# A change to a kernel

A Trainium2 kernel in raw Bass. Each change is traced through the code before it is run; then its result is given, and at the end why.

## The inputs

From the reference program:

~~~python
kernel_name = 'mk_xattn_ffn_d2_seqx_r8_f35d84'
~~~

The reference program's inputs, by name, type and shape:

~~~text
x: float32 [32, 128, 128]
ctx_1024: float32 [32, 77, 128]
L0_xattn_Wq: float32 [128, 128]
L0_xattn_bq: float32 [128]
L0_xattn_Wk: float32 [128, 128]
L0_xattn_bk: float32 [128]
L0_xattn_Wv: float32 [128, 128]
L0_xattn_bv: float32 [128]
L0_xattn_Wo: float32 [128, 128]
L0_xattn_bo: float32 [128]
L0_ffn_Wg: float32 [128, 16]
L0_ffn_w1: float32 [16, 128, 512]
L0_ffn_w2: float32 [16, 512, 128]
L1_ffn_W_up: float32 [512, 128]
L1_ffn_W_down: float32 [128, 512]
L1_ffn_W_q: float32 [512, 128]
L1_ffn_keys: float32 [4, 64, 2, 64]
L1_ffn_down_embed: float32 [512, 128]
L1_ffn_up_embed: float32 [512, 128]
~~~

## The kernel

This version passes the check below. Parts that the changes do not touch are left out, as marked.

~~~python
from contextlib import ExitStack
import numpy as np
import concourse.bass as bass
from concourse import mybir
F32 = mybir.dt.float32
BF16 = mybir.dt.bfloat16
U32 = mybir.dt.uint32
ALU = mybir.AluOpType
ACT = mybir.ActivationFunctionType
AXX = mybir.AxisListType.X
P = 128
D = 128
NT = 32
BT = 4
TT = 2 * BT
NB = NT // BT
NI = NB // 2
TK = 77
HEADS_A = 16
DH = D // HEADS_A
KJ = TK // HEADS_A
KA = KJ * HEADS_A
NE = 16
CAP = NT * P // NE
F = 512
FC = F // P
NBUF = 4
HP = 4
NK = 64
TOP = 8
PE_N = 512
XI = PE_N // NK
LATE = 4
SUMS = TOP + (TOP - 1) * LATE
DENSE = XI * NK
WIDE = DENSE + SUMS
HD = 1
EPS = 1e-5
MASKED = -1e30
DUMP = NT * P
class Steps:
    def __init__(self, eng, sem):
        self.eng, self.sem, self.n = eng, sem, 0
    def turn(self):
        self.eng.sem_clear(self.sem)
        self.n = 0
    def mark(self, ins):
        ins.then_inc(self.sem, 1)
        self.n += 1
        return self.n
    def need(self, n):
        self.eng.wait_ge(self.sem, n)
    def __call__(self, ins):
        self.need(self.mark(ins))
def program(nc, a):
    with ExitStack() as ctx:
        def sb(name, shape, dt=F32):
            return ctx.enter_context(nc.sbuf_tensor(f"{name}_sb", shape, dt))
        def sem(name):
            return ctx.enter_context(nc.semaphore(name))
        bank = [ctx.enter_context(nc.psum_tensor(f"bank{n}", [P, 512], F32)) for n in range(8)]
        two = range(2)
# ... lines 63 to 67 left out
        before = sb("before", [P, P], BF16)
# ... lines 69 to 91 left out
        wg = sb("wg", [P, NE])
        w_up_t = sb("w_up_t", [P, F])
        w_down_t = sb("w_down_t", [P, FC, D])
        down_t = sb("down_t", [P, PE_N])
        up_e = sb("up_e", [P, FC, D])
        wq1 = sb("wq1", [P, HP, D])
        keys1 = sb("keys1", [P, HP, NK])
# ... lines 99 to 131 left out
        w1 = [sb(f"w1_{b}", [P, F]) for b in range(NBUF)]
        w2 = [sb(f"w2_{b}", [P, FC, D]) for b in range(NBUF)]
        made_row = [sb(f"made_row{p}", [P, BT], U32) for p in two]
        yg = [sb(f"yg{p}", [P, BT, D]) for p in two]
# ... lines 136 to 142 left out
        picked = [sb(f"picked{p}", [P, HP, WIDE]) for p in two]
        xt = [sb(f"xt{p}", [P, P]) for p in two]
        h1 = [sb(f"h1{p}", [P, FC, P]) for p in two]
        near = [sb(f"near{p}", [P, HP, 3 * TOP]) for p in two]
        pair = [sb(f"pair{p}", [P, HP, SUMS]) for p in two]
        best = [sb(f"best{p}", [P, HP, TOP]) for p in two]
        bexp = [sb(f"bexp{p}", [P, HP, TOP]) for p in two]
        bsum = [sb(f"bsum{p}", [P, HP]) for p in two]
        w_t = [sb(f"w_t{p}", [P, FC, P]) for p in two]
        wts_kv, wts_a, wts_d, wts_z, ctx_in = map(sem, "wts_kv wts_a wts_d wts_z ctx_in".split())
        held = sem("held")
# ... lines 154 to 171 left out
        (x2_ready, cstat2_ready, crstd2_ready, cstat3_ready, crstd3_ready, cxn_ready, cxnt_mm, cxnt_ready, csc_mm, cmax_ready, cexp_ready, cpt_mm,
         cpt_ready, co_mm, x3_ready) = map(sem, (
            "x2_ready cstat2_ready crstd2_ready cstat3_ready crstd3_ready cxn_ready cxnt_mm cxnt_ready csc_mm cmax_ready cexp_ready cpt_mm "
            "cpt_ready co_mm x3_ready").split())
        (down_mm, xt3_mm, xt3_ready, cxh_ready, sim_mm, sim_ready, score_mm, up_mm, h1_ready, near_ready, vv_ready,
         best_ready, bexp_ready, norm_ready, pp_ready, picked_ready, weighed, silu_ready, tail_ready, wt_mm,
         out_mm, x4_ready) = map(sem, (
            "down_mm xt3_mm xt3_ready cxh_ready sim_mm sim_ready score_mm up_mm h1_ready near_ready vv_ready "
            "best_ready bexp_ready norm_ready pp_ready picked_ready weighed silu_ready tail_ready wt_mm "
            "out_mm x4_ready").split())
        xt_in = [sem(f"xt_in{p}") for p in two]
        wt_ready = [sem(f"wt_ready{p}") for p in two]
        def sims(p):
            return bank[4 * p + 1][:, :].rearrange("p (s h k) -> p s h k", s=2, h=HP)
        def top_y(p):
            return sims(p)[:, 0][:, :, 0:TOP]
        def most(p):
            return sims(p)[:, 0][:, :, TOP]
        stored = [sem(f"stored{p}") for p in two]
        block = ctx.enter_context(nc.Block())
        def load_expert(eng, e, b):
            eng.dma_start(w1[b][:, :], a["w1"][bass.ds(e, 1), :, :].rearrange("o m f -> m (o f)")).then_inc(w_in[b], 16)
            eng.dma_start(w2[b][:, :, :], a["w2"][bass.ds(e, 1), :, :].rearrange("o (c f) m -> f (o c) m", c=FC)
                          ).then_inc(w_in[b], 16)
        x_rows = a["x"].rearrange("b t d -> t b d")
        out_rows = a["out"].rearrange("b t d -> t b d")
        def begin(eng, sems, by=1):
            for s in sems:
                eng.sem_inc(s, by)
        def hold(eng, s, value):
            eng.wait_ge(s, value)
            eng.sem_inc(held, 1)
        @block.sync
        def _(sp):
            begin(sp, (*x_in, *xe_in, *y_out, *xt_in), 16)
            def load_blocks(i):
                for p in two:
                    sp.wait_ge(x_in[p], 16 + 32 * i)
                    sp.dma_start(x_all[:, bass.ds(i * TT + p * BT, BT), :],
                                 x_rows[:, bass.ds(i * TT + p * BT, BT), :]).then_inc(x_in[p], 16)
                    sp.dma_start(ctx_t[:, bass.ds(i * TT + p * BT, BT), :],
                                 a["ctx_t"][:, bass.ds(i * TT + p * BT, BT), :]).then_inc(x_in[p], 16)
            load_blocks(0)
            load_blocks(1)
            sp.dma_start(wq1[:, :, :], a["w_q"].rearrange("(c q) d -> q c d", q=P)).then_inc(wts_z, 16)
            sp.dma_start(keys1[:, :, :], a["keys"]).then_inc(wts_z, 16)
            for b in range(NBUF):
                load_expert(sp, b, b)
            sp.dma_start(ctx_nat[:, :, :], a["ctx"].rearrange("b k d -> k b d")).then_inc(ctx_in, 16)
            for t, src in ((w_up_t[:, :], a["w_up_t"]), (w_down_t[:, :, :], a["w_down_t"].rearrange("(c i) d -> i c d", c=FC)),
                           (down_t[:, :], a["down_t"]), (up_e[:, :, :], a["up_e"].rearrange("(c i) d -> i c d", c=FC))):
                sp.dma_start(t, src).then_inc(wts_d, 16)
            with sp.Fori(2, NI) as i:
                load_blocks(i)
            for p in two:
                sp.wait_ge(scattered[p], 16 * BT * NI)
            def load_slots(i, b):
                sp.wait_ge(xe_in[b], 16 + 16 * i)
                sp.dma_start(xe[b][:, :, :],
                             a["slots"][bass.ds(i * NBUF * CAP + b * CAP, CAP), :].rearrange("(s p) d -> p s d", p=P)
                             ).then_inc(xe_in[b], 16)
            def experts(i, more):
                for b in range(NBUF):
                    if more:
                        sp.wait_ge(xet_mm, 1 + NBUF * i + b + 1)
                        load_slots(i + 1, b)
                    sp.wait_ge(y_ready, 1 + NBUF * i + b + 1)
                    sp.dma_start(a["made"][bass.ds(i * NBUF * CAP + b * CAP, CAP), :].rearrange("(s p) d -> p s d", p=P),
                                 ye[b % 2][:, :, :]).then_inc(y_out[b % 2], 16)
                    if more:
                        load_expert(sp, i * NBUF + NBUF + b, b)
            for b in range(NBUF):
                load_slots(0, b)
            with sp.Fori(0, NE // NBUF - 1) as i:
                experts(i, True)
            experts(NE // NBUF - 1, False)
            def load_d(i):
                for p in two:
                    sp.wait_ge(up_mm, 1 + 2 * i)
                    sp.wait_ge(xt_in[p], 16 + 16 * i)
                    sp.dma_start(xt[p][:, :], x3_t[:, bass.ds(i * 2 + p, 1), :].rearrange("d o t -> d (o t)")
                                 ).then_inc(xt_in[p], 16)
            def store_d(i):
                for p in two:
                    sp.wait_ge(x4_ready, 1 + 2 * i + p + 1)
                    sp.dma_start(out_rows[:, bass.ds(i * 2 + p, 1), :],
                                 x_all[:, bass.ds(i * 2 + p, 1), :]).then_inc(stored[p], 16)
            sp.wait_ge(xt3_ready, 1 + 2)
            load_d(0)
            load_d(1)
            sp.wait_ge(xt3_ready, 1 + NB)
            with sp.Fori(2, NT // 2) as i:
                load_d(i)
                store_d(i - 2)
            store_d(NT // 2 - 2)
            store_d(NT // 2 - 1)
            for p in two:
                sp.wait_ge(stored[p], 16 * (NT // 2))
        @block.gpsimd
        def _(pool):
# ... lines 272 to 296 left out
            def root(ready, dst, src, less_mean, bias, done):
                pool.wait_ge(*ready)
                step(pool.tensor_tensor(dst, src, minus_half[:, :], ALU.pow))
                pool.tensor_tensor(bias, less_mean, dst, ALU.mult).then_inc(done, 1)
            def roots1(i):
                root((stat1_ready, i + 1), rstd[:, :], ve[:, :], nm[:, :], nb[:, :], rstd1_ready)
            def roots2(i):
                root((stat2_ready, i + 1), rstd2[:, :], ve2[:, :], nm2[:, :], nb2[:, :], rstd2_ready)
            def scatters(j):
                hold(pool, rows_ready, j + 1)
                for p in two:
                    for t in range(BT):
                        pool.indirect_dma_start(out=a["slots"], out_offset=bass.IndirectOffsetOnAxis(
                            ap=scatter_row[:, p * BT + t:p * BT + t + 1], axis=0), in_=xh[p][:, t, :], in_offset=None
                        ).then_inc(scattered[p], 16)
            def release(j):
                for p in two:
                    pool.wait_ge(scattered[p], 16 * BT * j + 16 * BT)
                pool.sem_inc(xh_free, 1)
# ... lines 316 to 333 left out
            for p in two:
                pool.wait_ge(y_out[p], 16 + 16 * (NE // 2))
            def gathers(i, p, first=False):
                if not first:
                    pool.wait_ge(x2_ready, 2 * i + p)
                pool.tensor_copy(made_row[p][:, :], gather_row[:, bass.ds(i * TT + p * BT, BT)]).then_inc(made_row_ready, 1)
# ... lines 340 to 345 left out
            def roots_c2(i):
                root((cstat2_ready, i + 1), rstd[:, :], ve[:, :], nm[:, :], nb[:, :], crstd2_ready)
            def roots_c3(i):
                root((cstat3_ready, i + 1), rstd2[:, :], ve2[:, :], nm2[:, :], nb2[:, :], crstd3_ready)
# ... lines 350 to 363 left out
            def sums(i, p):
                pool.wait_ge(near_ready, 2 * i + p + 1)
                pool.tensor_tensor(vv[p][:, :, 0:DENSE].rearrange("p h (i j) -> p h i j", i=XI),
                                   near[p][:, :, 2 * TOP:3 * TOP].unsqueeze(3).broadcast_to([P, HP, XI, NK]),
                                   sim_y[p][:, :, :].unsqueeze(2).broadcast_to([P, HP, XI, NK]),
                                   ALU.add).then_inc(vv_ready, 1)
            def weigh(i, p):
                pool.wait_ge(pp_ready, 2 * i + p + 1)
                pool.wait_ge(picked_ready, 1 + 2 * i + p + 1)
                pool.tensor_tensor(pp[p][:, :, :], pp[p][:, :, :], picked[p][:, :, :], ALU.mult).then_inc(weighed, 1)
            with pool.Fori(0, NT // 2) as i:
# ... lines 375 to 379 left out
        def _(act):
            begin(act, (*wt_ready, at_ready, xet_ready, cpt_ready, h1_ready, xt3_ready))
            for t, name in ((wk_t, "wk_t"), (wv_t, "wv_t")):
                act.dma_start(t[:, :], a[name]).then_inc(wts_kv, 16)
# ... lines 384 to 389 left out
            def copy(done, dst, src):
                act.activation(dst, src, ACT.Copy).then_inc(done, 1)
            def normalise(i, p, dst, scale, bias, done):
                for t in range(BT):
                    ins = act.activation(dst[:, t, :], x_all[:, bass.ds(i * TT + p * BT + t, 1), :].rearrange("p o d -> p (o d)"),
                                         ACT.Identity, bias=bias[:, p * BT + t:p * BT + t + 1], scale=scale[:, p * BT + t:p * BT + t + 1])
                ins.then_inc(done, 1)
            def tokens(i):
                act.wait_ge(rstd1_ready, i + 1)
                for p in two:
                    normalise(i, p, xn[p], rstd, nb, xn_ready)
            def turn(i, j, more):
                if i is not None:
                    for p in two:
                        act.wait_ge(xnt_mm, 2 * i + p + 1)
                        copy(xnt_ready, xn_t[p][:, :, :], bank[4 * p + 2][:, :].rearrange("p (b t) -> p b t", b=BT))
                    for p in two:
                        act.wait_ge(g_mm, 2 * i + p + 1)
                        act.activation(gk[p][:, :, :], bank[4 * p + 1][:, 0:BT * KA].rearrange("p (b k) -> p b k", b=BT), ACT.Copy)
                        copy(g_ready, ck[p][:, :, :], bank[4 * p + 1][0:1, BT * KA:2 * BT * KA].rearrange("p (b k) -> p b k", b=BT))
                if j is not None:
                    act.wait_ge(xh_free, 1 + j)
                    act.wait_ge(rstd2_ready, j + 1)
                    for p in two:
                        normalise(j, p, xh[p], rstd2, nb2, xh_ready)
                if i is not None:
                    for p in two:
                        act.wait_ge(shift_ready, 2 * i + p + 1)
                        act.activation(attn[p][:, :, :], attn[p][:, :, :], ACT.Exp, scale=DH ** -0.5).then_inc(exp_ready, 1)
                if j is not None:
                    for p in two:
                        act.wait_ge(xht_mm, 2 * j + p + 1)
                        copy(xht_ready, xh_t[p], bank[4 * p + 2][:, :].rearrange("p (b t) -> p b t", b=BT))
                if i is not None:
                    for p in two:
                        act.wait_ge(at_mm, 2 * i + p + 1)
                        copy(at_ready, attn_t[p][:, :, :], bank[4 * p + 3][0:KA, :].rearrange("p (b t) -> p b t", b=BT))
                if j is not None:
                    act.wait_ge(lshift_ready, j + 1)
                    act.activation(lexp[:, :, :], lexp[:, :, :], ACT.Exp).then_inc(lexp_ready, 1)
                if more:
                    tokens(i + 1)
            tokens(0)
            turn(0, None, True)
            with act.Fori(1, NI - 1) as i:
                turn(i, i - 1, True)
            turn(NI - 1, NI - 2, False)
            turn(None, NI - 1, False)
            with act.Fori(0, NE // NBUF) as i:
                def slots_out(b):
                    act.wait_ge(h_mm, 1 + NBUF * i + max(b - 1, 0))
                    act.wait_ge(xet_mm, 1 + NBUF * i + b + 1)
                    copy(xet_ready, xe_t[b % 2][:, :], bank[b % 2][:, 0:CAP])
                def relu_lo(b):
                    act.wait_ge(y_mm, 1 + NBUF * i + max(b - 1, 0))
                    act.wait_ge(h_mm, 1 + NBUF * i + b + 1)
                    act.activation(he[b % 2][:, 0:2, :], bank[2 + 2 * (b % 2)][:, :].rearrange("p (c s) -> p c s", c=2),
                                   ACT.Relu).then_inc(h_lo, 1)
# ... lines 448 to 453 left out
            def tokens(i):
                act.wait_ge(crstd2_ready, i + 1)
                for p in two:
                    normalise(i, p, xn[p], rstd, nb, cxn_ready)
            def last_tokens_out(j):
                for p in two:
                    act.wait_ge(xt3_mm, 2 * j + p + 1)
                    copy(xt3_ready, x3_t[:, bass.ds(j * TT + p * BT, BT), :],
                         bank[4 * p][:, :].rearrange("p (b t) -> p b t", b=BT))
            def turn(i, j, more):
                if i is not None:
                    for p in two:
                        act.wait_ge(cxnt_mm, 2 * i + p + 1)
                        copy(cxnt_ready, xn_t[p][:, :, :], bank[4 * p][:, :].rearrange("p (b t) -> p b t", b=BT))
                if i is not None:
                    for p in two:
                        act.wait_ge(cmax_ready, 2 * i + p + 1)
                        for t in range(BT):
                            ins = act.activation(sc[p][:, t, :], sc[p][:, t, :], ACT.Exp, bias=cmax[p][:, t:t + 1],
                                                 accum_out=csum[p][:, t:t + 1])
                        ins.then_inc(cexp_ready, 1)
                    for p in two:
                        act.wait_ge(cpt_mm, 2 * i + p + 1)
                        copy(cpt_ready, p_t[p][:, :, :], bank[4 * p + 2][0:TK, :].rearrange("p (b t) -> p b t", b=BT))
                if more:
                    tokens(i + 1)
                if j is not None:
                    last_tokens_out(j)
            tokens(0)
            turn(0, None, True)
            with act.Fori(1, NI - 1) as i:
                turn(i, i - 1, True)
            turn(NI - 1, NI - 2, False)
            def similarities(i, p):
                act.wait_ge(sim_mm, 2 * i + p + 1)
                act.activation(first[p][:, :, 2 * TOP:3 * TOP], sims(p)[:, 0, :, NK - XI:NK], ACT.Copy)
                copy(sim_ready, sim_y[p][:, :, :], sims(p)[:, 1])
            def hidden(i, p):
                act.wait_ge(up_mm, 1 + 2 * i + p + 1)
                act.activation(h1[p][:, :, :], bank[4 * p][:, :].rearrange("p (c t) -> p c t", c=FC), ACT.Silu
                               ).then_inc(h1_ready, 1)
            def exps(i, p):
                act.wait_ge(best_ready, 1 + 2 * i + p + 1)
                act.activation(bexp[p][:, :, :], best[p][:, :, :], ACT.Exp).then_inc(bexp_ready, 1)
                act.wait_ge(vv_ready, 2 * i + p + 1)
                act.activation(pp[p][:, :, :], vv[p][:, :, :], ACT.Exp).then_inc(pp_ready, 1)
            def silus(i, p):
                act.wait_ge(norm_ready, 2 * i + p + 1)
                act.wait_ge(weighed, 2 * i + p + 1)
                for h in range(HP):
                    ins = act.activation(pp[p][:, h, :], pp[p][:, h, :], ACT.Silu, scale=bsum[p][:, h:h + 1])
                ins.then_inc(silu_ready, 1)
            def weights_out(i, p):
                act.wait_ge(wt_mm, 2 * i + p + 1)
                copy(wt_ready[p], w_t[p][:, :, :], bank[4 * p][:, :].rearrange("p (c t) -> p c t", c=FC))
            def ahead(i):
                similarities(i, 0)
                similarities(i, 1)
                hidden(i, 0)
                hidden(i, 1)
            def turn(i, j, more):
                exps(i, 0)
                if j is not None:
                    weights_out(j, 1)
                exps(i, 1)
                if more:
                    ahead(i + 1)
                silus(i, 0)
                weights_out(i, 0)
                silus(i, 1)
            ahead(0)
            last_tokens_out(NI - 1)
            turn(0, None, True)
            with act.Fori(1, NT // 2 - 1) as i:
                turn(i, i - 1, True)
            turn(NT // 2 - 1, NT // 2 - 2, False)
            weights_out(NT // 2 - 1, 1)
        @block.tensor
        def _(pe):
            begin(pe, (xet_mm, h_mm, y_mm, up_mm))
            pe.wait_ge(consts, 1)
            def keys_values(i):
                for p in two:
                    pe.wait_ge(x_in[p], 16 + 32 * i + 32)
                    if i is not FIRST:
                        pe.wait_ge(shift_ready, 2 * i - 2 + p + 1)
                    kv = bank[4 * p][:, :].rearrange("p (v b k) -> p v b k", v=2, b=BT)
                    pe.matmul(kv[:, 0], wk_t[:, :], ctx_t[:, bass.ds(i * 2 * BT + p * BT, BT), 0:KA], start=True, stop=True)
                    pe.matmul(kv[:, 1], wv_t[:, :], ctx_t[:, bass.ds(i * 2 * BT + p * BT, BT), 0:KA], start=True, stop=True).then_inc(kv_mm, 1)
            def scores(i):
                for p in two:
                    pe.wait_ge(xn_ready, 2 * i + p + 1)
                    if i is not FIRST:
                        pe.wait_ge(xnt_ready, 2 * i)
                        pe.wait_ge(loc_read, i)
                    for t in range(BT):
                        ins = pe.transpose(bank[4 * p + 2][:, t * P:(t + 1) * P], xn[p][:, t, :], ident[:, :])
                    ins.then_inc(xnt_mm, 1)
                for p in two:
                    pe.wait_ge(km_ready, 2 * i + p + 1)
                    pe.wait_ge(x1_ready, 1 + 2 * i)
                    kf = km[p][:, :, :].rearrange("p b k -> p (b k)")
                    pe.matmul(bank[4 * p + 1][:, 0:BT * KA], wq[:, :], kf, start=True, stop=True)
                    pe.matmul(bank[4 * p + 1][0:1, BT * KA:2 * BT * KA], bq[:, :], kf, start=True, stop=True).then_inc(g_mm, 1)
                for p in two:
                    pe.wait_ge(xnt_ready, 2 * i + p + 1)
                    pe.wait_ge(g_ready, 2 * i + p + 1)
                    pe.wait_ge(vm_ready, 2 * i + p + 1)
                    pe.matmul(bank[4 * p][:, 0:BT * KA], ones_row[:, :], ck[p][:, :, :].rearrange("o b k -> o (b k)"),
                              start=True, stop=False)
                    for t in range(BT):
                        ins = pe.matmul(bank[4 * p][:, t * KA:(t + 1) * KA], xn_t[p][:, t, :], gk[p][:, t, :],
                                        start=False, stop=t == BT - 1)
                    ins.then_inc(sc_mm, 1)
            def values(i):
                for p in two:
                    pe.wait_ge(vm_ready, 2 * i + p + 1)
                    pe.wait_ge(at_ready, 1 + 2 * i)
                    for t in range(BT):
                        ins = pe.matmul(bank[4 * p + 3][0:KA, t * D:(t + 1) * D], vm[p][:, t, :], wo_t[:, :], start=True, stop=True)
                    ins.then_inc(u_mm, 1)
# ... lines 575 to 581 left out
            def attention(i, p):
                pe.wait_ge(at_ready, 1 + 2 * i + p + 1)
                for t in range(BT):
                    ins = pe.matmul(bank[4 * p + 1][:, t * D:(t + 1) * D], attn_t[p][:, t, :], uv[p][:, t, :], start=True, stop=True)
                ins.then_inc(o_mm, 1)
            def tokens_t(j, last=False):
                for p in two:
                    pe.wait_ge(xh_ready, 2 * j + p + 1)
                    if last:
                        pe.wait_ge(loc_read, 1 + j)
                    else:
                        pe.wait_ge(xnt_ready, 2 * j + 4)
                    for t in range(BT):
                        ins = pe.transpose(bank[4 * p + 2][:, t * P:(t + 1) * P], xh[p][:, t, :], ident[:, :])
                    ins.then_inc(xht_mm, 1)
            def logits(j):
                pe.wait_ge(xht_ready, 2 * j + 2)
                for p in two:
                    for t in range(BT):
                        ins = pe.matmul(bank[2][:, (p * BT + t) * NE:(p * BT + t + 1) * NE], xh_t[p][:, t, :], wg[:, :],
                                        start=True, stop=True)
                ins.then_inc(lg_mm, 1)
            def places(j):
                o = bank[2][:, 256:256 + TT * NE]
                pe.wait_ge(oh_ready, j + 1)
                pe.matmul(o, before[:, :], onehot[:, :, :], start=True, stop=False)
                for t in range(TT - 1):
                    left = TT - 1 - t
                    pe.matmul(o[:, (t + 1) * NE:].rearrange("p (b e) -> p b e", b=left), ones_bf[:, :],
                              onehot[:, t:t + 1, :].broadcast_to([P, left, NE]), start=False, stop=False)
                pe.wait_ge(carry_ready, 1 + j)
                pe.matmul(o.rearrange("p (b e) -> p b e", b=TT), ones_bf[:, :],
                          carry[:, :].unsqueeze(1).broadcast_to([P, TT, NE]), start=False, stop=True).then_inc(loc_mm, 1)
            FIRST = 0
            pe.wait_ge(wts_kv, 64)
            keys_values(FIRST)
            pe.wait_ge(consts, 2)
            pe.wait_ge(wts_a, 16 * 5)
            scores(FIRST)
            values(FIRST)
            probabilities_t(FIRST)
            for p in two:
                attention(FIRST, p)
            keys_values(1)
            def turn(i, more):
                scores(i)
                tokens_t(i - 1)
                values(i)
                logits(i - 1)
                probabilities_t(i)
                attention(i, 0)
                places(i - 1)
                attention(i, 1)
                if more:
                    keys_values(i + 1)
            with pe.Fori(1, NI - 1) as i:
                turn(i, True)
            turn(NI - 1, False)
            pe.wait_ge(wts_z, 32)
            pe.wait_ge(x1_ready, 1 + NB)
# ... lines 642 to 652 left out
            with pe.Fori(0, NE // NBUF) as i:
                def slots_t(b):
                    pe.wait_ge(xe_in[b], 16 + 16 * i + 16)
                    pe.wait_ge(xet_ready, 1 + NBUF * i + max(b - 1, 0))
                    for s in two:
                        ins = pe.transpose(bank[b % 2][:, s * P:(s + 1) * P], xe[b][:, s, :], ident[:, :])
                    ins.then_inc(xet_mm, 1)
                def hidden(b):
                    pe.wait_ge(w_in[b], 32 * i + 32)
                    pe.wait_ge(xet_ready, 1 + NBUF * i + b + 1)
                    for c in range(FC):
                        ins = pe.matmul(bank[2 + 2 * (b % 2) + c // 2][:, (c % 2) * CAP:(c % 2 + 1) * CAP],
                                        w1[b][:, c * P:(c + 1) * P], xe_t[b % 2][:, :], start=True, stop=True)
                    ins.then_inc(h_mm, 1)
                def make(b):
                    pe.wait_ge(h_lo, NBUF * i + b + 1)
                    pe.wait_ge(h_hi, NBUF * i + b + 1)
                    pe.wait_ge(y_ready, 1 + NBUF * i + max(b - 1, 0))
                    for s in two:
                        for c in range(FC):
                            ins = pe.matmul(bank[6 + b % 2][:, s * D:(s + 1) * D], he[b % 2][:, c, s * P:(s + 1) * P],
                                            w2[b][:, c, :], start=c == 0, stop=c == FC - 1)
                    ins.then_inc(y_mm, 1)
                slots_t(0)
                slots_t(1)
                hidden(0)
                hidden(1)
                for b in range(2, NBUF):
                    slots_t(b)
                    make(b - 2)
                    hidden(b)
                make(NBUF - 2)
                make(NBUF - 1)
            pe.wait_ge(y_ready, 1 + NE)
            pe.wait_ge(ctx_in, 16)
            def scores(i):
                for p in two:
                    pe.wait_ge(cxn_ready, 2 * i + p + 1)
                    if i is not FIRST:
                        pe.wait_ge(xt3_ready, 2 * i - 1)
                    for t in range(BT):
                        ins = pe.transpose(bank[4 * p][:, t * P:(t + 1) * P], xn[p][:, t, :], ident[:, :])
                    ins.then_inc(cxnt_mm, 1)
                for p in two:
                    pe.wait_ge(cxnt_ready, 2 * i + p + 1)
                    for t in range(BT):
                        ins = pe.matmul(bank[4 * p + 1][:, t * TK:(t + 1) * TK], xn_t[p][:, t, :],
                                        ctx_t[:, bass.ds(i * 2 * BT + p * BT + t, 1), :].rearrange("d o k -> d (o k)"),
                                        start=True, stop=True)
                    ins.then_inc(csc_mm, 1)
            def attention(i):
# ... lines 704 to 708 left out
                for p in two:
# ... lines 710 to 715 left out
                    ins.then_inc(co_mm, 1)
            def tokens_t(j, last=False):
                for p in two:
                    pe.wait_ge(cxh_ready, 2 * j + p + 1)
                    if last:
                        pe.wait_ge(h1_ready, 1 + 2)
                    else:
                        pe.wait_ge(cxnt_ready, 2 * j + 4)
                    for t in range(BT):
                        ins = pe.transpose(bank[4 * p][:, t * P:(t + 1) * P], xh[p][:, t, :], ident[:, :])
                    ins.then_inc(xt3_mm, 1)
            scores(FIRST)
            attention(FIRST)
            with pe.Fori(1, NI) as i:
                scores(i)
                attention(i)
                tokens_t(i - 1)
            pe.wait_ge(wts_d, 64)
            def keys(i):
                for p in two:
                    pe.wait_ge(xt_in[p], 32 + 16 * i)
                    pe.wait_ge(best_ready, 1 + 2 * i - 2 + p + 1 if i is not FIRST else 1)
                    pe.matmul(bank[4 * p + 1][:, :], xt[p][:, :], z1[:, :], start=True, stop=True).then_inc(sim_mm, 1)
            def scores(i):
                for p in two:
                    pe.wait_ge(picked_ready, 1 + 2 * i - 2 + p + 1 if i is not FIRST else 1)
                    pe.matmul(bank[4 * p + 2][:, :], xt[p][:, :], down_t[:, :], start=True, stop=True).then_inc(score_mm, 1)
            def up(i):
                for p in two:
                    pe.wait_ge(h1_ready, 1 + 2 * i)
                    for c in range(FC):
                        ins = pe.matmul(bank[4 * p][:, c * P:(c + 1) * P], w_up_t[:, c * P:(c + 1) * P], xt[p][:, :],
                                        start=True, stop=True)
                    ins.then_inc(up_mm, 1)
            def down(i):
                for p in two:
                    pe.wait_ge(h1_ready, 1 + 2 * i + p + 1)
                    pe.wait_ge(x4_ready, 1 + 2 * i - 2 + p + 1 if i is not FIRST else 1)
                    for c in range(FC):
                        pe.matmul(bank[4 * p + 3][:, 0:D], h1[p][:, c, :], w_down_t[:, c, :], start=c == 0, stop=False)
            def back(j, p):
                pe.wait_ge(tail_ready, 2 * j + p + 1)
                for c in range(FC):
                    for h in range(HP):
                        n = P - 1 if c == FC - 1 and h > 0 else P
                        ins = pe.matmul(bank[4 * p][0:n, c * P:(c + 1) * P], pp[p][:, h, c * P:c * P + n], ident[:, :],
                                        is_transpose=True, start=h == 0, stop=h == HP - 1)
                ins.then_inc(wt_mm, 1)
                pe.wait_ge(wt_ready[p], 1 + j + 1)
                for c in range(FC):
                    ins = pe.matmul(bank[4 * p + 3][:, 0:D], w_t[p][:, c, :], up_e[:, c, :], start=False, stop=c == FC - 1)
                ins.then_inc(out_mm, 1)
            def ahead(i):
                keys(i)
                scores(i)
                up(i)
            def turn(i, more):
                back(i - 1, 0)
                back(i - 1, 1)
                if more:
                    keys(i + 1)
                down(i)
                if more:
                    scores(i + 1)
                    up(i + 1)
            keys(FIRST)
            scores(FIRST)
            pe.wait_ge(xt3_ready, 1 + 2 * (NI - 1))
            up(FIRST)
            tokens_t(NI - 1, last=True)
            pe.wait_ge(xt3_ready, 1 + NB)
            pe.wait_ge(x3_ready, 1 + NB)
            down(FIRST)
            ahead(1)
            with pe.Fori(1, NT // 2 - 1) as i:
                turn(i, True)
            turn(NT // 2 - 1, False)
            back(NT // 2 - 1, 0)
            back(NT // 2 - 1, 1)
        @block.vector
        def _(dve):
            begin(dve, (loc_read, x1_ready, carry_ready, y_ready, x3_ready, x4_ready, x2_ready, best_ready, picked_ready))
            step = Steps(dve, dve_steps)
            def blk(i, p):
                return bass.ds(i * 2 * BT + p * BT, BT)
            def tile(i, p, t):
                return bass.ds(i * 2 * BT + p * BT + t, 1)
            def x_tile(i, p, t):
                return x_all[:, tile(i, p, t), :].rearrange("p o d -> p (o d)")
            def statistics(i, done, mv, ve, nm):
                for p in two:
                    for t in range(BT):
                        ins = dve.bn_stats(bn[:, p * BT + t, :], x_tile(i, p, t))
                step(ins)
                for t in range(TT):
                    ins = dve.bn_aggr(mv[:, t, :], bn[:, t, :])
                step(ins)
                dve.tensor_scalar(nm[:, :], mv[:, :, 0], -1.0, None, ALU.mult)
                dve.tensor_scalar(ve[:, :], mv[:, :, 1], EPS, None, ALU.add).then_inc(done, 1)
            def statistics1(i, after=None):
                if after is not None:
                    dve.wait_ge(xn_ready, 2 * after + 2)
                for p in two:
                    hold(dve, x_in[p], 16 + 32 * i + 32)
                statistics(i, stat1_ready, mv, ve, nm)
            def keys_values(i):
                for p in two:
                    dve.wait_ge(kv_mm, 2 * i + p + 1)
                    kv = bank[4 * p][:, :].rearrange("p (v b k) -> p v b k", v=2, b=BT)
                    for v, (dst, bias, done) in enumerate(((km, bk, km_ready), (vm, bv, vm_ready))):
                        dve.scalar_tensor_tensor(out=dst[p][:, :, :], in0=kv[:, v], scalar=bias[:, 0:1],
                                                 in1=head_mask[:, :].unsqueeze(1).broadcast_to([P, BT, KA]),
                                                 op0=ALU.add, op1=ALU.mult).then_inc(done, 1)
# ... lines 829 to 870 left out
            def rows(j):
# ... lines 872 to 894 left out
                step(dve.tensor_tensor(gate[:, tiles], lsum[:, :], valid[:, :], ALU.mult))
            def turn(i, j, more):
                step.turn()
                if i is not None:
                    keys_values(i)
                if more:
                    statistics1(i + 1, after=i)
                if i is not None:
                    shift(i, 0)
                    shift(i, 1)
                    divide(i, 0)
                    divide(i, 1)
                    values(i)
                if j is not None:
                    choices(j)
                    rows(j)
                if i is not None:
                    add_attention(i)
# ... lines 913 to 929 left out
                def relu_hi(b):
                    dve.wait_ge(y_mm, 1 + NBUF * i + max(b - 1, 0))
                    dve.wait_ge(h_mm, 1 + NBUF * i + b + 1)
                    dve.tensor_scalar(he[b % 2][:, 2:4, :], bank[3 + 2 * (b % 2)][:, :].rearrange("p (c s) -> p c s", c=2),
                                      0.0, None, ALU.max).then_inc(h_hi, 1)
                def rows_out(b):
                    dve.wait_ge(y_mm, 1 + NBUF * i + b + 1)
                    dve.wait_ge(y_out[b % 2], 16 + 32 * i + 16 * (b // 2))
                    dve.tensor_copy(ye[b % 2][:, :, :], bank[6 + b % 2][:, 0:CAP].rearrange("p (s d) -> p s d", s=2)
                                    ).then_inc(y_ready, 1)
# ... lines 940 to 946 left out
            def combine(i, p):
                dve.wait_ge(gathered[p], 16 * BT * i + 16 * BT)
                for t in range(BT):
                    ins = dve.scalar_tensor_tensor(out=x_tile(i, p, t), in0=yg[p][:, t, :], scalar=gate[:, tile(i, p, t)],
                                                   in1=x_tile(i, p, t), op0=ALU.mult, op1=ALU.add)
                ins.then_inc(x2_ready, 1)
            def combined_statistics(i):
                hold(dve, x2_ready, 1 + 2 * i + 2)
                statistics(i, cstat2_ready, mv, ve, nm)
            def last_tokens(j):
                dve.wait_ge(crstd3_ready, j + 1)
                for p in two:
                    for t in range(BT):
                        n = p * BT + t
                        ins = dve.tensor_scalar(xh[p][:, t, :], x_tile(j, p, t), mv2[:, n, 0:1], rstd2[:, n:n + 1],
                                                ALU.subtract, ALU.mult)
                    ins.then_inc(cxh_ready, 1)
# ... lines 964 to 970 left out
            def add_attention(i):
# ... lines 972 to 981 left out
                statistics(i, cstat3_ready, mv2, ve2, nm2)
            def turn(i, j, more):
                step.turn()
                for p in two:
                    if more:
                        combine(i + 1, p)
                    maximum(i, p)
                if more:
                    combined_statistics(i + 1)
                if j is not None:
                    last_tokens(j)
                add_attention(i)
# ... lines 994 to 997 left out
            with dve.Fori(1, NI - 1) as i:
                turn(i, i - 1, True)
            turn(NI - 1, NI - 2, False)
            def near_tops(i, p):
                hold(dve, sim_ready, 2 * i + p + 1)
                for h in range(HP):
                    ins = dve.max(first[p][:, h, TOP:2 * TOP], sims(p)[:, 0, h, 0:NK - XI])
                step(ins)
                for h in range(HP):
                    ins = dve.max(top_y(p)[:, h, :], sims(p)[:, 1, h, :])
                for h in range(HP):
                    ins = dve.max(first[p][:, h, 0:TOP], first[p][:, h, TOP:3 * TOP])
                step(ins)
                step(dve.tensor_tensor(most(p), first[p][:, :, 0], top_y(p)[:, :, 0], ALU.add))
                dve.tensor_tensor(near[p][:, :, :], first[p][:, :, :], most(p).unsqueeze(2).broadcast_to([P, HP, 3 * TOP]),
                                  ALU.subtract).then_inc(near_ready, 1)
            def best_pairs(i, p):
                dve.wait_ge(near_ready, 2 * i + p + 1)
                top = top_y(p)
                for dst, at in ((vv[p][:, :, DENSE:WIDE], TOP), (pair[p][:, :, :], 0)):
                    dve.tensor_tensor(dst[:, :, 0:TOP], near[p][:, :, at:at + 1].broadcast_to([P, HP, TOP]), top, ALU.add)
                    ins = dve.tensor_tensor(dst[:, :, TOP:SUMS].rearrange("p h (r c) -> p h r c", c=LATE),
                                            near[p][:, :, at + 1:at + TOP].unsqueeze(3).broadcast_to([P, HP, TOP - 1, LATE]),
                                            top[:, :, 0:LATE].unsqueeze(2).broadcast_to([P, HP, TOP - 1, LATE]), ALU.add)
                step(ins)
                for h in range(HP):
                    ins = dve.max(best[p][:, h, :], pair[p][:, h, :])
                ins.then_inc(best_ready, 1)
            def pick(i, p):
                got = bank[4 * p + 2]
                dve.wait_ge(best_ready, 1 + 2 * i + p + 1)
                dve.wait_ge(vv_ready, 2 * i + p + 1)
                dve.wait_ge(score_mm, 2 * i + p + 1)
                for lo, hi, scores in ((DENSE, WIDE, got[:, PE_N - 1:PE_N].broadcast_to([P, SUMS])), (0, DENSE, got[:, :])):
                    for h in range(HP):
                        ins = dve.scalar_tensor_tensor(out=picked[p][:, h, lo:hi], in0=vv[p][:, h, lo:hi],
                                                       scalar=best[p][:, h, TOP - 1:TOP], in1=scores,
                                                       op0=ALU.is_ge, op1=ALU.mult)
                ins.then_inc(picked_ready, 1)
            def norms(i, p):
                dve.wait_ge(bexp_ready, 2 * i + p + 1)
                step(dve.tensor_reduce(bsum[p][:, :], bexp[p][:, :, :], AXX, ALU.add))
                dve.reciprocal(bsum[p][:, :], bsum[p][:, :]).then_inc(norm_ready, 1)
            def tail(j, p):
                dve.wait_ge(silu_ready, 2 * j + p + 1)
                dve.tensor_reduce(pp[p][:, 0, PE_N - 1:PE_N], pp[p][:, :, PE_N - 1:WIDE], mybir.AxisListType.XY, ALU.add
                                  ).then_inc(tail_ready, 1)
            def result(j, p):
                dve.wait_ge(out_mm, 2 * j + p + 1)
                xs = x_all[:, bass.ds(2 * j + p, 1), :].rearrange("p o d -> p (o d)")
                dve.tensor_tensor(xs, xs, bank[4 * p + 3][:, 0:D], ALU.add).then_inc(x4_ready, 1)
            def stage_c_last():
                dve.wait_ge(xt3_mm, 2 * (NI - 1))
                last_tokens(NI - 1)
            def turn(i, j, more, before_picks=None):
                step.turn()
                near_tops(i, 1)
                if j is not None:
                    tail(j, 1)
                best_pairs(i, 0)
                if before_picks is not None:
                    before_picks()
                pick(i, 0)
                if j is not None:
                    result(j, 0)
                best_pairs(i, 1)
                pick(i, 1)
                norms(i, 0)
                norms(i, 1)
                if j is not None:
                    result(j, 1)
                if more:
                    near_tops(i + 1, 0)
                tail(i, 0)
            step.turn()
            near_tops(0, 0)
            turn(0, None, True, before_picks=stage_c_last)
            with dve.Fori(1, NT // 2 - 1) as i:
                turn(i, i - 1, True)
            turn(NT // 2 - 1, NT // 2 - 2, False)
            tail(NT // 2 - 1, 1)
            result(NT // 2 - 1, 0)
            result(NT // 2 - 1, 1)
def kernel(**inputs):
    from concourse import bacc
    from concourse.bass_utils import run_bass_kernel_spmd
    i = {name: np.asarray(value) for name, value in inputs.items()}
    keys = i["L1_ffn_keys"].transpose(2, 0, 3, 1)
    keys = keys.reshape(2, HP // 2, 2 * NK, NK).reshape(HP, P, NK).transpose(1, 0, 2)
    arrays = {
        "x": i["x"], "ctx": i["ctx_1024"], "ctx_t": i["ctx_1024"].transpose(2, 0, 1),
        "wq": i["L0_xattn_Wq"], "wk_t": i["L0_xattn_Wk"].T, "wv_t": i["L0_xattn_Wv"].T, "wo_t": i["L0_xattn_Wo"].T,
        "bq": i["L0_xattn_bq"], "bk": i["L0_xattn_bk"], "bv": i["L0_xattn_bv"], "bo": i["L0_xattn_bo"],
        "wg": i["L0_ffn_Wg"], "w1": i["L0_ffn_w1"], "w2": i["L0_ffn_w2"],
        "w_up_t": i["L1_ffn_W_up"].T, "w_down_t": i["L1_ffn_W_down"].T, "w_q": i["L1_ffn_W_q"], "keys": keys,
        "down_t": i["L1_ffn_down_embed"].T, "up_e": i["L1_ffn_up_embed"],
    }
    arrays = {name: np.ascontiguousarray(value) for name, value in arrays.items()}
    nc = bacc.Bacc("TRN2", target_bir_lowering=False, num_devices=1)
    args = {name: nc.dram_tensor(name, value.shape, F32, kind="ExternalInput").ap() for name, value in arrays.items()}
    args["out"] = nc.dram_tensor("out", (NT, P, D), F32, kind="ExternalOutput").ap()
    args["slots"] = nc.dram_tensor("slots", (DUMP + NT * P, D), F32, kind="Internal").ap()
    args["made"] = nc.dram_tensor("made", (NE * CAP, D), F32, kind="Internal").ap()
# ... lines 1101 to 1103 left out
~~~

## The check

Each version is built for the chip and then run in the instruction-level simulator with its race detector on. The run must end, and the outputs must be finite and agree with the reference within bounds. A version can fail by a data race, a semaphore race, a deadlock, NaN or inf, wrong values, a read of memory that it has not written, or a refusal by the build. The simulator fills memory that was never written with NaN and refuses most reads of bytes that still belong to an earlier tile.

## Change 1, to the kernel above

~~~diff
--- before.py
+++ after.py
@@ -247,6 +247,7 @@
             experts(NE // NBUF - 1, False)
             def load_d(i):
                 for p in two:
+                    sp.wait_ge(score_mm, 2 * i)
                     sp.wait_ge(up_mm, 1 + 2 * i)
                     sp.wait_ge(xt_in[p], 16 + 16 * i)
                     sp.dma_start(xt[p][:, :], x3_t[:, bass.ds(i * 2 + p, 1), :].rearrange("d o t -> d (o t)")
@@ -492,9 +493,12 @@
                 act.wait_ge(up_mm, 1 + 2 * i + p + 1)
                 act.activation(h1[p][:, :, :], bank[4 * p][:, :].rearrange("p (c t) -> p c t", c=FC), ACT.Silu
                                ).then_inc(h1_ready, 1)
+            def best_exps(i):
+                for p in two:
+                    act.wait_ge(best_ready, 1 + 2 * i + p + 1)
+                    act.activation(bexp[p][:, :, :], best[p][:, :, :], ACT.Exp).then_inc(bexp_ready, 1)
             def exps(i, p):
                 act.wait_ge(best_ready, 1 + 2 * i + p + 1)
-                act.activation(bexp[p][:, :, :], best[p][:, :, :], ACT.Exp).then_inc(bexp_ready, 1)
                 act.wait_ge(vv_ready, 2 * i + p + 1)
                 act.activation(pp[p][:, :, :], vv[p][:, :, :], ACT.Exp).then_inc(pp_ready, 1)
             def silus(i, p):
@@ -506,27 +510,33 @@
             def weights_out(i, p):
                 act.wait_ge(wt_mm, 2 * i + p + 1)
                 copy(wt_ready[p], w_t[p][:, :, :], bank[4 * p][:, :].rearrange("p (c t) -> p c t", c=FC))
-            def ahead(i):
-                similarities(i, 0)
-                similarities(i, 1)
-                hidden(i, 0)
-                hidden(i, 1)
             def turn(i, j, more):
+                if j is not None:
+                    silus(j, 1)
                 exps(i, 0)
-                if j is not None:
+                best_exps(i)
+                if j is not None:
+                    weights_out(j, 0)
                     weights_out(j, 1)
+                if more:
+                    similarities(i + 1, 0)
+                    similarities(i + 1, 1)
                 exps(i, 1)
+                silus(i, 0)
                 if more:
-                    ahead(i + 1)
-                silus(i, 0)
-                weights_out(i, 0)
-                silus(i, 1)
-            ahead(0)
+                    hidden(i + 1, 0)
+                    hidden(i + 1, 1)
+            similarities(0, 0)
+            similarities(0, 1)
+            hidden(0, 0)
+            hidden(0, 1)
             last_tokens_out(NI - 1)
             turn(0, None, True)
             with act.Fori(1, NT // 2 - 1) as i:
                 turn(i, i - 1, True)
             turn(NT // 2 - 1, NT // 2 - 2, False)
+            silus(NT // 2 - 1, 1)
+            weights_out(NT // 2 - 1, 0)
             weights_out(NT // 2 - 1, 1)
         @block.tensor
         def _(pe):
@@ -736,62 +746,66 @@
                     pe.wait_ge(xt_in[p], 32 + 16 * i)
                     pe.wait_ge(best_ready, 1 + 2 * i - 2 + p + 1 if i is not FIRST else 1)
                     pe.matmul(bank[4 * p + 1][:, :], xt[p][:, :], z1[:, :], start=True, stop=True).then_inc(sim_mm, 1)
-            def scores(i):
-                for p in two:
-                    pe.wait_ge(picked_ready, 1 + 2 * i - 2 + p + 1 if i is not FIRST else 1)
-                    pe.matmul(bank[4 * p + 2][:, :], xt[p][:, :], down_t[:, :], start=True, stop=True).then_inc(score_mm, 1)
-            def up(i):
-                for p in two:
-                    pe.wait_ge(h1_ready, 1 + 2 * i)
-                    for c in range(FC):
-                        ins = pe.matmul(bank[4 * p][:, c * P:(c + 1) * P], w_up_t[:, c * P:(c + 1) * P], xt[p][:, :],
-                                        start=True, stop=True)
-                    ins.then_inc(up_mm, 1)
-            def down(i):
-                for p in two:
-                    pe.wait_ge(h1_ready, 1 + 2 * i + p + 1)
-                    pe.wait_ge(x4_ready, 1 + 2 * i - 2 + p + 1 if i is not FIRST else 1)
-                    for c in range(FC):
-                        pe.matmul(bank[4 * p + 3][:, 0:D], h1[p][:, c, :], w_down_t[:, c, :], start=c == 0, stop=False)
-            def back(j, p):
+            def up(i, p):
+                pe.wait_ge(h1_ready, 1 + 2 * i - 2 + p + 1 if i is not FIRST else 1)
+                for c in range(FC):
+                    ins = pe.matmul(bank[4 * p][:, c * P:(c + 1) * P], w_up_t[:, c * P:(c + 1) * P], xt[p][:, :],
+                                    start=True, stop=True)
+                ins.then_inc(up_mm, 1)
+            def scores(i, p):
+                pe.wait_ge(picked_ready, 1 + 2 * i - 2 + p + 1 if i is not FIRST else 1)
+                pe.matmul(bank[4 * p + 2][:, :], xt[p][:, :], down_t[:, :], start=True, stop=True).then_inc(score_mm, 1)
+            def down(i, p):
+                pe.wait_ge(h1_ready, 1 + 2 * i + p + 1)
+                pe.wait_ge(x4_ready, 1 + 2 * i - 2 + p + 1 if i is not FIRST else 1)
+                for c in range(FC):
+                    pe.matmul(bank[4 * p + 3][:, 0:D], h1[p][:, c, :], w_down_t[:, c, :], start=c == 0, stop=False)
+            def back(j, p, more=True):
                 pe.wait_ge(tail_ready, 2 * j + p + 1)
+                if more:
+                    pe.wait_ge(h1_ready, 1 + 2 * j + 2 + p + 1)
                 for c in range(FC):
                     for h in range(HP):
                         n = P - 1 if c == FC - 1 and h > 0 else P
                         ins = pe.matmul(bank[4 * p][0:n, c * P:(c + 1) * P], pp[p][:, h, c * P:c * P + n], ident[:, :],
                                         is_transpose=True, start=h == 0, stop=h == HP - 1)
                 ins.then_inc(wt_mm, 1)
+            def add_experts(j, p):
                 pe.wait_ge(wt_ready[p], 1 + j + 1)
                 for c in range(FC):
                     ins = pe.matmul(bank[4 * p + 3][:, 0:D], w_t[p][:, c, :], up_e[:, c, :], start=False, stop=c == FC - 1)
                 ins.then_inc(out_mm, 1)
-            def ahead(i):
-                keys(i)
-                scores(i)
-                up(i)
-            def turn(i, more):
-                back(i - 1, 0)
-                back(i - 1, 1)
+            def turn(i, j, more):
+                if j is not None:
+                    back(j, 0)
+                    back(j, 1)
                 if more:
                     keys(i + 1)
-                down(i)
-                if more:
-                    scores(i + 1)
-                    up(i + 1)
+                if j is not None:
+                    add_experts(j, 0)
+                    add_experts(j, 1)
+                for p in two:
+                    down(i, p)
+                    if more:
+                        up(i + 1, p)
+                        scores(i + 1, p)
             keys(FIRST)
-            scores(FIRST)
+            for p in two:
+                scores(FIRST, p)
             pe.wait_ge(xt3_ready, 1 + 2 * (NI - 1))
-            up(FIRST)
+            for p in two:
+                up(FIRST, p)
             tokens_t(NI - 1, last=True)
             pe.wait_ge(xt3_ready, 1 + NB)
             pe.wait_ge(x3_ready, 1 + NB)
-            down(FIRST)
-            ahead(1)
+            turn(FIRST, None, True)
             with pe.Fori(1, NT // 2 - 1) as i:
-                turn(i, True)
-            turn(NT // 2 - 1, False)
-            back(NT // 2 - 1, 0)
-            back(NT // 2 - 1, 1)
+                turn(i, i - 1, True)
+            turn(NT // 2 - 1, NT // 2 - 2, False)
+            for p in two:
+                back(NT // 2 - 1, p, more=False)
+            for p in two:
+                add_experts(NT // 2 - 1, p)
         @block.vector
         def _(dve):
             begin(dve, (loc_read, x1_ready, carry_ready, y_ready, x3_ready, x4_ready, x2_ready, best_ready, picked_ready))
@@ -1051,26 +1065,29 @@
                 last_tokens(NI - 1)
             def turn(i, j, more, before_picks=None):
                 step.turn()
-                near_tops(i, 1)
+                best_pairs(i, 1)
                 if j is not None:
                     tail(j, 1)
-                best_pairs(i, 0)
                 if before_picks is not None:
                     before_picks()
                 pick(i, 0)
+                norms(i, 0)
+                pick(i, 1)
                 if j is not None:
                     result(j, 0)
-                best_pairs(i, 1)
-                pick(i, 1)
-                norms(i, 0)
                 norms(i, 1)
                 if j is not None:
                     result(j, 1)
                 if more:
                     near_tops(i + 1, 0)
+                    best_pairs(i + 1, 0)
                 tail(i, 0)
+                if more:
+                    near_tops(i + 1, 1)
             step.turn()
             near_tops(0, 0)
+            best_pairs(0, 0)
+            near_tops(0, 1)
             turn(0, None, True, before_picks=stage_c_last)
             with dve.Fori(1, NT // 2 - 1) as i:
                 turn(i, i - 1, True)
~~~

### Trace

1. The diff, in order.
- SP `load_d`: adds `sp.wait_ge(score_mm, 2 * i)` before the load of `xt[p]`.
- ACT: `bexp` work leaves `exps` for `best_exps(i)`. `ahead` is dissolved. In `turn`, `silus(j, 1)` and `exps(i, 0)` come before `weights_out(j, 0)`, and `similarities(i + 1, 1)` comes before `exps(i, 1)`. `hidden` goes last, and an epilogue is added. It touches `pp`, `vv`, `bexp`, `sim_y`, `first`, `h1`, `w_t` and banks 4p, 4p+1.
- PE: `up`, `scores` and `down` are per p. `up` waits on `h1_ready` per p. `back` gains an `h1_ready` wait and loses its second half to `add_experts`. `turn` is reordered over banks 4p to 4p+3.
- DVE: `best_pairs(i + 1, 0)` and `near_tops(i + 1, 1)` move into turn i, with `best_pairs` ahead of `tail(i, 0)`. Picks and norms are reordered, and the prologue is extended.

2. Is `xt[p]` safe to reload? PE now runs up before scores. `load_d(1)` waits for `score_mm` 2, the count after `scores(0, 1)`, and `up_mm` 3, after `up(0, 1)` (start 1). The keys matmuls precede both on PE, and matmuls complete in program order. For i = 15 the values are 30 and 31, reached by `scores(14, 1)` and `up(14, 1)`. The added wait closes this.

3. Bank 4p. `up(i+1, p)` overwrites what `hidden(i, p)` read and what `weights_out(i-1, p)` read. The first is closed by `pe.wait_ge(h1_ready, 1 + 2 * i - 2 + p + 1 ...)`, called with i+1. The second is closed by `wt_ready[p]` in `add_experts`, which precedes it. `back(i-1, p)` writes the bank after `up(i, p)`; its wait `h1_ready >= 1 + 2 * j + 2 + p + 1` with j = i-1 is exactly `hidden(i, p)`. In the first trip, `pe.wait_ge(xt3_ready, 1 + NB)` covers `last_tokens_out` before `up(1, p)`.

4. Banks 4p+1, 4p+2 and 4p+3. `keys(i+1)` waits for `best_pairs(i, p)`, the last DVE reader of `top_y(p)`. ACT reads that bank before `sim_ready`, which DVE awaited in `near_tops`. `scores(i+1, p)` waits for `pick(i, p)`. `down(i, p)` waits for `x4_ready` 1+2(i-1)+p+1, which is `result(i-1, p)`. Each overwrite is behind its reader. `h1[p]` is rewritten by `hidden(i+1, p)` only after `up(i+1, p)`, issued after `down(i, p)` on PE, so its reads precede the signal.

5. Deadlock? DVE's prologue needs `sim_ready` 1 and 2, which ACT supplies before `hidden(0, ·)`. `best_pairs(0, 1)` follows, then `stage_c_last` feeds `tokens_t(NI - 1)`, whose other wait, `h1_ready` 3, comes from `hidden(0, 1)`. In turn 0, PE's `keys(1)` needs `best_ready` 2 and 3 (given), and `up(1, 0)` raises `up_mm` to 4, as `hidden(1, 0)` expects. ACT's `silus(0, 0)` needs `pick(0, 0)` and `norms(0, 0)`, whose `bexp_ready` comes from `best_exps(0)` earlier. In turn 1, `back(0, 1)` needs `tail(0, 1)`, which needs `silus(0, 1)`, first on ACT in turn 1. The Pool loop's order is left out, but each of its waits has a producer here. Last turn: `back(15, p, more=False)` drops the `h1_ready` wait that nobody would meet. No cycle shows.

6. Counts. `bexp_ready` rises in order 2i+p+1 from `best_exps`, and `norms(i, p)` expects that. `near_ready` and `best_ready` still go p=0, p=1 per i. `norm_ready`, `silu_ready` and `tail_ready` also alternate: silus(i,0), silus(i,1); tail(i,0), then tail(i,1) in turn i+1. `step.turn()` clears only after DVE's own step waits. No semaphore has increments that swap.

7. `vv[0]`. `best_pairs(i+1, 0)` writes `vv[0][:, :, DENSE:WIDE]` in DVE turn i. Has ACT's `exps(i, 0)` read the old one? `near_tops(i+1, 0)` holds on `sim_ready` 2i+3, signalled by `similarities(i+1, 0)`, after `exps(i, 0)` on ACT. The Trainium skill (ScalarE queue, strict FIFO) supports that order. `vv[1]` is next rewritten after `tail(i, 0)`, whose `silu_ready` comes from `silus(i, 0)`, after `exps(i, 1)`. Both close.

8. `pp[0]`. Who still reads it when `exps(i, 0)` writes it? Readers of turn i-1's contents include DVE `tail(i-1, 0)`, which also writes column `PE_N - 1`, and PE `back(i-1, 0)` through `pe.matmul(..., pp[p][:, h, c * P:c * P + n], ...)`. Previously `weights_out(i-1, 0)`, with `act.wait_ge(wt_mm, 2 * i + p + 1)`, preceded the next `exps(·, 0)` on ACT. Now the order is `silus(j, 1)`, `exps(i, 0)`, `best_exps(i)`, `weights_out(j, 0)`.

9. Run i = 1. ACT after `silus(0, 0)`: `hidden(1, 0)`, `hidden(1, 1)` (`up_mm` 4, 5), `silus(0, 1)` (`norm_ready` 2, `weighed` 2), then `exps(1, 0)` waits for `best_ready` 4 and `vv_ready` 3. `best_ready` 4 comes from `best_pairs(1, 0)`, which DVE issues before `tail(0, 0)`. `vv_ready` 3 comes from Pool's `sums(1, 0)`, which waits for `near_ready` 3, also before `tail(0, 0)`. `norm_ready` 2 and `weighed` 2 descend from `norms(0, 1)` and `pick(0, 1)`, earlier still. `up(1, 1)` on PE precedes `back(0, 0)`. Nothing in this chain contains `tail_ready` 1 or `wt_mm` 1.

10. So `act.activation(pp[p][:, :, :], vv[p][:, :, :], ACT.Exp)` for turn 1 is unordered with `back(0, 0)`, and also with `tail(0, 0)`. PE starts `back(0, 0)` only after `tail_ready` 1 and then does 16 transposes out of `pp[0]`. The same holds for i = 2 to 15: `best_ready` 2i+2 and `vv_ready` 2i+1 both predate `tail(i-1, 0)`. This is a read racing a write in SBUF.

11. `pp[1]`: `exps(i, 1)` comes after `weights_out(j, 1)`, which waits for `wt_mm` 2i, so that half is ordered.

12. `sim_y[1]`. `similarities(i+1, 1)` rewrites it, while Pool's `sums(i, 1)` reads it. The old guard was `exps(i, 1)` with `vv_ready` 2i+2, issued before `ahead(i + 1)`. Now the write precedes `exps(i, 1)`. Its own wait, `sim_mm` 2i+4, follows `best_pairs(i, 1)`, which waits only for `near_ready`. In turn 0 no `vv_ready` 2 lies on the path: a second unordered pair. For p = 0, `exps(i, 0)` with `vv_ready` 2i+1 still stands in front.

13. Remaining: `bexp`, `best` and `bsum`. `best_exps(i)` follows `best_pairs(i, p)`, issued after `norms(i-1, p)` on DVE. `norms(i, p)` follows `tail(i-1, p)`, hence the silus that read `bsum[p]`. `picked[p]` is rewritten by `pick(i, p)` after `tail(i-1, p)`, hence after its weigh. These hold.

14. Weighing. No hang, count error or illegal operand shows. The missing order on `pp[0]` is in every turn from 1, independent of the omitted Pool lines, and the one on `sim_y[1]` already occurs in turn 0. Wrong values could follow, but the race detector should object first. The forecast is a data race on SBUF between ACT's early writes and the readers on Pool, DVE and PE.

Verdict before the run: it fails with a data race (chance of passing: 4 in 100).

### Result

The version failed with a data race.

~~~text
RaceCondition: Single-core race (core 0)
WRITE(sim_y1_sb) without proper synchronization with prior op READ(sim_y1_sb) which is Pool instruction #131, but this WRITE is only synchronized with Pool instructions through #130.
Prior Instruction I-714 :  PL TensorTensor wait:S[near_ready]>=R[Pool_tmp_711] out=[dt.float32@arena_sb_set+2192:[[8768, 128], [548, 4], [1, 512]]] in=[dt.float32@near1_sb_set+16:[[96, 128], [24, 4], [1, 8], [0, 64]], dt.float32@sim_y1_sb_set:[[256, 128], [64, 4], [0, 8], [1, 64]]] op=AluOpType.add  update:S[vv_ready]++1
Current Instruction I-1288 : ACT Activation out=[dt.float32@sim_y1_sb_set:[[256, 128], [1, 256]]] in=[dt.float32@bank5_set+256:[[512, 128], [1, 256]], 0, 1, 0] func=ActivationFunctionType.Copy  update:S[sim_ready]++1
  F
~~~

## Trying a fix

Step 12 found this: I-1288 is `similarities(i + 1, 1)` rewriting `sim_y1_sb`, I-714 is Pool's `sums(i, 1)`, number 131, while ACT is synchronized only through 130. A wait for `vv_ready` 2i+2 is missing. Step 10's unreported `pp[0]` race needs `weights_out(j, 0)` before `exps(i, 0)`.

~~~diff
--- before.py
+++ after.py
@@ -514,11 +514,12 @@
                 if j is not None:
                     silus(j, 1)
+                    weights_out(j, 0)
                 exps(i, 0)
                 best_exps(i)
                 if j is not None:
-                    weights_out(j, 0)
                     weights_out(j, 1)
                 if more:
                     similarities(i + 1, 0)
+                    act.wait_ge(vv_ready, 2 * i + 2)
                     similarities(i + 1, 1)
                 exps(i, 1)
~~~

The new wait puts Pool's read of `sim_y[1]` before its rewrite. `wt_mm` 2j+1 now covers `tail(j, 0)` and `back(j, 0)` before `exps(i, 0)`. Deadlock is the new risk, but `hidden(i, 0)`, `silus(j, 0)`, the picks of turn j and `near_tops(i, 1)` need nothing behind either wait. Counts stay unchanged. Pool's loop order is left out, and a race hidden behind the first one remains possible. Chance of passing: 86 in 100.

The patched version passed the check.

The pass confirms that no reported race, deadlock or wrong value remains in the simulator; the patched version was not run on a chip. The patch cures the fault. Its two edits, the added wait and the moved `weights_out(j, 0)`, ran together, so the run does not prove alone that the move was needed. The patch gives up running `exps(i, 0)` and `best_exps(i)` ahead of `weights_out(j, 0)`. `similarities(i + 1, 1)` still precedes `exps(i, 1)`.

## Why change 1 failed

The rule comes from the code and the Trainium skill's architecture overview: engines run in parallel and only semaphores order them. Before the change, `exps(i, 1)` carried the wait for `vv_ready` 2i+2 in front of `ahead(i + 1)`. The `near_ready` count behind `sim_mm` starts Pool's read but does not show its end. A chip could read next-turn similarities in `sums`. Harm was not run.

The trace in hindsight. Step 12 decided it and named the reported pair.

Steps 8 to 10 named a second fault, ACT's `exps(i, 0)` over `pp[0]` against `tail(i-1, 0)` and `back(i-1, 0)`. It stands by the code, but no message shows it. The patched version lacks it: `weights_out(j, 0)` now waits for that `back`, which itself waited for `tail_ready`, before `exps(i, 0)` writes.

The result settles that `sim_y[1]` is caught first. Steps 5 and 9 touch the Pool loop, whose order is left out. The patched version ran to its end, but the absence of a deadlock in the failing version stays untested, since that run stopped at the race.

To carry over. When a producer for the next turn is moved ahead of a consumer step on one engine, list every wait that step carried for other buffers. Here `vv_ready` in `exps(i, 1)` was also the only guard of `sim_y[1]` against Pool's read.
